# Four graph layers with attention, polynomial filtering, residuals and layer normalisation

A Trainium2 kernel in Tile, and a series of changes to it. Each change is traced through the code, then its result is given.

The kernel runs four graph layers over 4096 nodes of 128 features, keeps `x`, `xT` and the layer results in SBUF `state` tiles, and streams adjacency blocks through `chunk` tiles of the pool `ld`. In its last phase `tc.manual_schedule` keeps the code's order on PE, VectorE, ScalarE and Pool, and Python generators in `chains` and `pieces` decide what that order is. The attention layer goes through eight passes: `load` copies adjacency rows to the PSUM tile `ap`, `step` forms `tau` and `tau2` on VectorE and Pool, and `product` accumulates `den` and `num` on PE. `finish`, `layer3_blocks` and `layer3_product` of a finished pass are threaded between the steps of later passes. The waits and slots that Tile tracks for the tags `px`, `pp`, `den`, `num` and `a` order the engines.

## The inputs

The reference program's inputs, by name, type and shape:

~~~text
x: float32 [4096, 128]
adj: float32 [4096, 4096]
L0_gnn_W: float32 [128, 128]
L0_gnn_a: float32 [256, 1]
L1_gnn_W0: float32 [3, 128, 256]
L1_gnn_b0: float32 [256]
L1_gnn_W1: float32 [3, 256, 128]
L1_gnn_b1: float32 [128]
L2_gnn_weight: float32 [128, 128]
L2_gnn_att_src: float32 [1, 4, 32]
L2_gnn_att_dst: float32 [1, 4, 32]
L2_gnn_bias: float32 [128]
L3_gnn_W_self: float32 [128, 128]
L3_gnn_W_neigh: float32 [128, 128]
~~~

## The kernel

This version passes the check below. Parts that the changes do not touch are left out, as marked.

~~~python
from collections import deque
from contextlib import ExitStack
import numpy as np
import concourse.bass as bass
import concourse.tile as tile
from concourse import mybir
from concourse.masks import make_identity
from concourse._compat import with_exitstack
F32 = mybir.dt.float32
BF16 = mybir.dt.bfloat16
I32 = mybir.dt.int32
AF = mybir.ActivationFunctionType
ALU = mybir.AluOpType
AX = mybir.AxisListType
PSUM = bass.MemoryType.PSUM
P = 128
IB = 512
TB = IB // P
WB = 2 * IB
OWN, OWN4 = 704, 576
LN_EPS = 1e-5
ALPHA = 0.2
E_MAX = 60.0
GAP = 64.0
@with_exitstack
def adj_resnorm_d4(ctx: ExitStack, tc: tile.TileContext, x_in, xT_in, adj, adjT, w0g, w0gT, a0, w1a, b1a,
                   w1b, b1b, w2, w2T, att_src, att_dst, b2, w3s, w3n, out):
    nc = tc.nc
    N, F = x_in.shape
    NT = N // P
    NB = N // IB
    NW = N // WB
    HID = w1a.shape[2]
    HH = HID // P
    H = att_src.shape[1]
    FO = F // H
    const = ctx.enter_context(tc.tile_pool(name="const", bufs=1))
    state = ctx.enter_context(tc.tile_pool(name="state", bufs=1))
    small = ctx.enter_context(tc.tile_pool(name="small", bufs=3))
    def load_const(src, shape, name):
        t = const.tile(shape, F32, name=name)
        nc.scalar.dma_start(t, src)
        return t
    x = state.tile([P, NT, F], F32, name="x")
    xT = state.tile([P, N], F32, name="xT")
# ... lines 46 to 53 left out
    ATS = load_const(att_src.rearrange("o h f -> (h f) o"), [P, 1], "ATS")
    ATD = load_const(att_dst.rearrange("o h f -> (h f) o"), [P, 1], "ATD")
    B2R = load_const(b2.to_broadcast([P, F]), [P, F], "B2R")
    W2S = const.tile([P, F + H], F32, name="W2S")
    nc.scalar.dma_start(W2S[:, 0:F], w2T)
    W3 = const.tile([P, 2, F], F32, name="W3")
    nc.scalar.dma_start(W3[:, 0, :], w3n)
    nc.scalar.dma_start(W3[:, 1, :], w3s)
    ident = const.tile([P, P], F32, name="ident")
    make_identity(nc, ident)
    eps = const.tile([P, 1], F32, name="eps")
    nc.vector.memset(eps, LN_EPS)
    ones = const.tile([P, 1], F32, name="ones")
    nc.vector.memset(ones, 1.0)
    rdeg = const.tile([P, NT], F32, name="rdeg")
    mv = const.tile([P, NT, 2], F32, name="mv")
    es = const.tile([P, NT, H], F32, name="es")
    cs = const.tile([P, NT, H], F32, name="cs")
    deg = const.tile([P, NT, NW + 1], F32, name="deg")
    flag = const.tile([1, 1], I32, name="flag")
    WD = const.tile([P, 96], F32, name="WD")
    selD = const.tile([96, H, P], BF16, name="selD")
    def later_constants(psum, name):
        with tc.tile_pool(name="setup", bufs=1) as pool:
            att = pool.tile([P, 2, H], F32, name="att")
            nc.vector.memset(att, 0.0)
            for h in range(H):
                hp = slice(h * FO, (h + 1) * FO)
                nc.vector.tensor_copy(att[hp, 0, h:h + 1], ATS[hp, :])
                nc.vector.tensor_copy(att[hp, 1, h:h + 1], ATD[hp, :])
            nc.vector.memset(WD, 0.0)
            pw = psum.tile([P, 2, H], F32, name=name)
            nc.tensor.matmul(pw, W2, att.rearrange("p s h -> p (s h)"), start=True, stop=True)
            nc.vector.tensor_copy(W2S[:, F:F + H], pw[:, 0, :])
            for part in range(3):
                nc.vector.tensor_copy(WD[:, 32 * part:32 * part + H], pw[:, 1, :])
            rows = pool.tile([96, H], F32, name="rows")
            nc.vector.tensor_reduce(rows, ident[0:96, :].rearrange("p (q c) -> p c q", q=4)[:, 0:H, 0:3], AX.X, ALU.add)
            nc.vector.tensor_copy(selD, rows[:, :, None].to_broadcast([96, H, P]))
            nc.vector.tensor_tensor(W3[:, 1, :], W3[:, 1, :], ident, ALU.add)
            mean = pool.tile([P, P], F32, name="mean")
            nc.vector.memset(mean, 1.0 / F)
            pw = psum.tile([P, 2 * F], F32, name=name)
            nc.tensor.matmul(pw, mean, W3.rearrange("p s f -> p (s f)"), start=True, stop=True)
            nc.vector.tensor_sub(W3.rearrange("p s f -> p (s f)"), W3.rearrange("p s f -> p (s f)"), pw)
    def chunk(pool, src, ib, c, name="chunk"):
        t = pool.tile([P, TB, IB], F32, name=name)
        nc.sync.dma_start(t, src[ib, c])
        return t
    def transpose4(pool, name, src):
        p = pool.tile([P, TB, P], F32, name=name)
        for k in range(TB):
            nc.tensor.transpose(p[:, k, :], src(k), ident)
        return p
    def stats(r, t):
        st = small.tile([P, 6], F32, name="st")
        nc.vector.bn_stats(st, r)
        nc.vector.bn_aggr(mv[:, t, :], st)
    def normalize(r, ts):
        s = small.tile([P, len(ts)], F32, name="rstd")
        nc.scalar.activation(s, mv[:, ts[0]:ts[-1] + 1, 1], AF.Sqrt, bias=eps)
        nc.vector.reciprocal(s, s)
        for k, t in enumerate(ts):
            nc.vector.tensor_scalar(r[:, k, :], r[:, k, :], mv[:, t, 0:1], s[:, k:k + 1],
                                    op0=ALU.subtract, op1=ALU.mult)
    def normalize_x(g, pool, name):
        normalize(x[:, g * TB:(g + 1) * TB, :], range(g * TB, (g + 1) * TB))
        p = transpose4(pool, name, lambda k: x[:, g * TB + k, :])
        nc.scalar.copy(xT[:, g * IB:(g + 1) * IB], p.rearrange("p k i -> p (k i)"))
    def layer0_general(ps_acc, ps_tr, ps_mm):
        nc.scalar.dma_start(xT, xT_in)
        nc.scalar.dma_start(x, x_in.rearrange("(t p) f -> p t f", p=P))
        with tc.tile_pool(name="g0", bufs=1) as l0:
            hw = state.tile([P, NT, F], F32, name="hw", tag="v")
            ep = l0.tile([P, N], F32, name="ep")
            em = l0.tile([P, N], F32, name="em")
            with tc.tile_pool(name="g0a", bufs=2) as l0a, tc.tile_pool(name="g0ld", bufs=4) as ld:
                u = l0a.tile([P, NT, 2], F32, name="u", bufs=1)
                for g in range(NB):
                    blk = slice(g * IB, (g + 1) * IB)
                    pT = ps_acc.tile([P, IB], F32, name="pacc")
                    nc.tensor.matmul(pT, W0, xT[:, blk], start=True, stop=True)
                    hwT = l0a.tile([P, IB], F32, name="hwT")
                    nc.scalar.copy(hwT, pT)
                    pn = ps_mm.tile([P, TB, F], F32, name="pmm")
# ... lines 139 to 142 left out
                    pu = ps_tr.tile([P, TB, 2], F32, name="ptr")
# ... lines 144 to 146 left out
                up = l0a.tile([P, NT, 2, 3], BF16, name="up", bufs=1)
                un = l0a.tile([P, NT, 2, 3], BF16, name="un", bufs=1)
# ... lines 149 to 154 left out
                sel = l0a.tile([6, 2, P], F32, name="sel", bufs=1)
# ... lines 156 to 158 left out
                for ib in range(NB):
                    pe = ps_acc.tile([6, IB], F32, name="pacc")
                    for c in range(NB):
                        a = chunk(ld, adjT, ib, c)
                        pos = l0a.tile([P, TB, IB], BF16, name="pos")
                        neg = l0a.tile([P, TB, IB], BF16, name="neg")
# ... lines 165 to 172 left out
                    parts = l0a.tile([6, IB], F32, name="parts")
                    nc.scalar.copy(parts, pe)
                    for s, e in ((0, ep), (1, em)):
                        pb = ps_mm.tile([P, IB], F32, name="pmm")
# ... lines 177 to 180 left out
                lo = l0a.tile([P, 2], F32, name="lo", bufs=1)
# ... lines 182 to 186 left out
            with tc.tile_pool(name="g0r", bufs=2) as l0r:
                for t in range(NT):
                    a = l0r.tile([P, N], F32, name="arow")
                    nc.sync.dma_start(a.rearrange("p (w i) -> p w i", w=NW), adj[:, t // 2, :, t % 2, :].rearrange("w p i -> p w i"))
                    s = l0r.tile([P, N], F32, name="s")
                    m = small.tile([P, 1], F32, name="m")
                    mq = small.tile([P, 4], F32, name="mq")
                    nc.vector.scalar_tensor_tensor(s, a, 0.0, ep, op0=ALU.is_gt, op1=ALU.mult)
                    for h in range(4):
                        q = slice(h * N // 4, (h + 1) * N // 4)
                        sn = l0r.tile([P, N // 4], F32, name="sn")
# ... lines 198 to 202 left out
                    z = small.tile([P, 1], F32, name="zr")
# ... lines 204 to 206 left out
                    gT = l0r.tile([P, NT, P], F32, name="gT", bufs=1)
                    po = ps_acc.tile([P, F], F32, name="pacc")
# ... lines 209 to 217 left out
    def layer0(ld, ps_acc, ps_tr, ps_mm):
        with tc.tile_pool(name="l0", bufs=1) as l0, tc.tile_pool(name="l0w", bufs=2) as l0w, \
                tc.tile_pool(name="l0k", bufs=3) as l0k, \
                tc.tile_pool(name="ps_den", bufs=2, space=PSUM) as ps_den:
            hw = state.tile([P, NT, F], F32, name="hw", tag="v")
            numT = state.tile([P, N], F32, name="numT", tag="yn")
            edges = xT
            u = l0.tile([P, NT, 2], F32, name="u")
            both = l0.tile([P, NT, 32], BF16, name="both")
            xp = l0.tile([P, NT, 32], BF16, name="xp")
            e = l0.tile([P, NT], F32, name="e")
            xe = l0.tile([P, NT], F32, name="xe")
            den = l0.tile([P, NT], F32, name="den")
            bad = l0.tile([P, NB * NB + 2], F32, name="bad")
            sel = l0.tile([P, 2], F32, name="sel")
# ... lines 233 to 238 left out
            def split3(dst, col, v):
                for part in range(3):
                    nc.vector.tensor_copy(dst[:, :, col + part], v)
                    if part < 2:
                        nc.vector.tensor_sub(v, v, dst[:, :, col + part])
            WA = l0.tile([P, F + 2], F32, name="WA")
            pw = ps_mm.tile([P, 2], F32, name="pmm")
# ... lines 246 to 248 left out
            for g in range(NB):
                tb = slice(g * TB, (g + 1) * TB)
                for half in range(2):
                    two = slice(g * TB + 2 * half, g * TB + 2 * half + 2)
                    pn = ps_mm.tile([P, 2, F + 2], F32, name="pmm")
# ... lines 254 to 260 left out
            def masks(a):
                pos = l0w.tile([P, TB, IB], BF16, name="pos", bufs=4)
                nc.vector.tensor_scalar(pos, a, 0.0, None, op0=ALU.is_gt)
                return pos
            def edge_sums(pe, pos, j, wgt, first, last):
                for k in range(TB):
                    nc.tensor.matmul(pe[32 * k:32 * k + 32, :], wgt[:, j * TB + k, :], pos[:, k, :],
                                     start=first, stop=last)
            def columns(parts):
                pc = ps_tr.tile([P, TB, 2], F32, name="ptr")
                for k in range(TB):
                    nc.tensor.matmul(pc[:, k, :], parts[:, k * P:(k + 1) * P], sel, start=True, stop=True)
                return pc
            def product(p, j, a, first, last):
                for k in range(TB):
                    nc.tensor.matmul(p, hw[:, j * TB + k, :], a[:, k, :], start=first and k == 0,
                                     stop=last and k == TB - 1)
            def diagonal(i, p, pe, a, pos):
                product(p, i, a, i == 0, True)
                edge_sums(pe, pos, i, xp, True, True)
                nc.scalar.copy(numT[:, i * IB:(i + 1) * IB], p)
                nc.scalar.copy(edges[:, i * IB:(i + 1) * IB], pe)
            def add(i, p, pe):
                for acc, part in ((numT, p), (edges, pe)):
                    blk = acc[:, i * IB:(i + 1) * IB]
                    nc.vector.tensor_add(blk, part, blk)
            def above(i, kept):
                p = ps_acc.tile([P, IB], F32, name="pacc")
                pe = ps_mm.tile([P, IB], F32, name="pmm")
                for n, (j, a) in enumerate(kept):
                    edge_sums(pe, masks(a), j, xp, n == 0, n == len(kept) - 1)
                    product(p, j, a, n == 0, n == len(kept) - 1)
                add(i, p, pe)
            rest = None
            kept = {}
            for i in range(NB):
                tb = slice(i * TB, (i + 1) * TB)
                p = None
                pe = ps_den.tile([P, IB], F32, name="pden")
# ... lines 300 to 302 left out
                for n, j in enumerate(order):
# ... lines 304 to 311 left out
                    junk = l0w.tile([P, TB, IB], BF16, name="junk", bufs=1)
# ... lines 313 to 317 left out
                    if j <= i and p is None and n > 0:
                        p = ps_acc.tile([P, IB], F32, name="pacc")
# ... lines 320 to 326 left out
                parts = l0w.tile([P, IB], F32, name="parts")
# ... lines 328 to 343 left out
            def finish(i):
                tb = slice(i * TB, (i + 1) * TB)
                nc.vector.tensor_add(den[:, tb], columns(edges[:, i * IB:(i + 1) * IB])[:, :, 1], den[:, tb])
                z = small.tile([P, TB], F32, name="z")
                nc.vector.tensor_scalar_max(z, den[:, tb], 1e-27)
                nc.vector.reciprocal(z, z)
                nc.vector.scalar_tensor_tensor(z, den[:, tb], 0.0, z, op0=ALU.is_gt, op1=ALU.mult)
                q = transpose4(ps_tr, "ptr", lambda k: numT[:, (i * TB + k) * P:(i * TB + k + 1) * P])
                for k in range(TB):
                    t = i * TB + k
                    nc.vector.scalar_tensor_tensor(x[:, t, :], q[:, k, :], z[:, k:k + 1], x[:, t, :],
                                                   op0=ALU.mult, op1=ALU.add)
                    stats(x[:, t, :], t)
                normalize_x(i, ps_tr, "ptr")
# ... lines 358 to 361 left out
            for i in range(NB - 3):
                p = None
                for j in range(i + 3, NB):
                    a = chunk(ld, adjT, i, j)
                    if p is None:
                        p = ps_acc.tile([P, IB], F32, name="pacc")
                        pe = ps_den.tile([P, IB], F32, name="pden")
# ... lines 369 to 384 left out
            total = small.tile([P, 2], F32, name="total")
            nc.vector.tensor_reduce(total[:, 0:1], bad, AX.X, ALU.add)
            nc.vector.tensor_scalar(total[:, 1:2], total[:, 0:1], 0.0, None, op0=ALU.not_equal)
            pb = ps_mm.tile([1, 2], F32, name="pmm")
# ... lines 389 to 391 left out
    def network(usual):
        with ExitStack() as whole:
            enter = lambda **kw: whole.enter_context(tc.tile_pool(reuse_waits="tile", **kw))
            with ExitStack() as first, ExitStack() as l1h_pool:
                ps_acc, ps_tr, ps_mm = [first.enter_context(tc.tile_pool(name=n, bufs=2, space=PSUM, reuse_waits="tile"))
# ... lines 397 to 403 left out
                dv = state.tile([96, N], BF16, name="dv")
                l1w = l1h_pool.enter_context(tc.tile_pool(name="l1w", bufs=2, reuse_waits="tile"))
                l1h = l1h_pool.enter_context(tc.tile_pool(name="l1h", bufs=1, reuse_waits="tile"))
                W1A = l1h.tile([P, 3, HID], F32, name="W1A")
                nc.scalar.dma_start(W1A, w1a.rearrange("k p f -> p k f"))
                W1B = l1h.tile([P, 3 * HH, F], F32, name="W1B")
                nc.scalar.dma_start(W1B, w1b.rearrange("k (h p) f -> p (k h) f", p=P))
                def elu(dst, p, bias):
                    r = l1w.tile([P, IB], F32, name="elu_r")
                    n = l1w.tile([P, IB], F32, name="elu_n")
                    nc.scalar.activation(r, p, AF.Relu, bias=bias)
                    nc.vector.tensor_scalar(n, p, bias, 0.0, op0=ALU.add, op1=ALU.min)
                    nc.scalar.activation(n, n, AF.Exp)
                    nc.vector.scalar_tensor_tensor(dst, n, -1.0, r, op0=ALU.add, op1=ALU.add)
                def propagate(stationary, order=range(NB), beside=None):
                    for ib in range(NB):
                        p = ps_acc.tile([P, IB], F32, name="pacc")
                        for n, c in enumerate(order):
                            a = chunk(ld, adjT, ib, c)
                            for k in range(TB):
                                nc.tensor.matmul(p, stationary(c * TB + k), a[:, k, :], start=n == 0 and k == 0,
                                                 stop=n == NB - 1 and k == TB - 1)
                            if beside and n == 0:
                                beside(p, ib)
                        yield ib, slice(ib * IB, (ib + 1) * IB), p
                t1 = state.tile([P, NT, F], F32, name="t1", tag="yn")
                t1T = l1h.tile([P, N], F32, name="t1T")
                hT = l1h.tile([P, HH, N], F32, name="hT")
                wd = l1h.tile([P, HH, F], F32, name="wd")
                nc.vector.tensor_sub(wd, W1B[:, 0:HH, :], W1B[:, 2 * HH:3 * HH, :])
                w2x = l1h.tile([P, HH, F], F32, name="w2x")
# ... lines 435 to 439 left out
                v = state.tile([P, NT, F], F32, name="v")
                for ib, blk, p in propagate(lambda jt: t1[:, jt, :]):
                    t2T = l1w.tile([P, IB], F32, name="t2T")
                    nc.vector.scalar_tensor_tensor(t2T, p, 2.0, xT[:, blk], op0=ALU.mult, op1=ALU.subtract)
                    for hh in range(HH):
                        ph = ps_mm.tile([P, IB], F32, name="pmm")
# ... lines 446 to 448 left out
                    q = ps_tr.tile([P, TB, F], F32, name="ptr")
# ... lines 450 to 454 left out
                w = state.tile([P, NT, F], F32, name="w", tag="yn")
                h0T = xT
                def times_w1(p, ib):
                    for hh in range(HH):
                        nc.tensor.matmul(p, W1B[:, HH + hh, :], hT[:, hh, ib * IB:(ib + 1) * IB], start=False, stop=False)
                for ib, blk, p in propagate(lambda jt: v[:, jt, :], beside=times_w1):
                    lvT = l1w.tile([P, IB], F32, name="t2T")
# ... lines 462 to 464 left out
                    ph = ps_mm.tile([P, IB], F32, name="pmm")
# ... lines 466 to 472 left out
            hc = state.tile([P, NT, H, FO], F32, name="hc", tag="v")
            y = xT.rearrange("p (t f) -> p t f", f=F)
            first_sums = ExitStack()
            ps_first = first_sums.enter_context(tc.tile_pool(name="ps_first", bufs=1, space=PSUM, reuse_waits="tile"))
            l2w = enter(name="l2w", bufs=1)
            def block_end(ib, p):
                blk = slice(ib * IB, (ib + 1) * IB)
                tb = slice(ib * TB, (ib + 1) * TB)
                oT = l2w.tile([P, IB], F32, name="oT", tag="z")
                rn = l2w.tile([P, 2, IB], F32, name="rn", tag="nd")
                r, n = rn[:, 0, :], rn[:, 1, :]
                nc.vector.tensor_add(oT, p, h0T[:, blk])
                nc.vector.tensor_scalar(n, oT, B1B, 0.0, op0=ALU.add, op1=ALU.min)
                nc.scalar.activation(n, n, AF.Exp)
                nc.scalar.activation(r, oT, AF.Relu, bias=B1B)
                nc.vector.scalar_tensor_tensor(oT, n, -1.0, r, op0=ALU.add, op1=ALU.add)
                yield
                q = transpose4(ps_x, "px", lambda k: oT[:, k * P:(k + 1) * P])
                yield
                nc.vector.tensor_add(x[:, tb, :], q, x[:, tb, :])
                for t in range(ib * TB, (ib + 1) * TB):
                    stats(x[:, t, :], t)
                s = small.tile([P, TB], F32, name="rstd")
                m = small.tile([P, TB], F32, name="mean")
                nc.scalar.activation(s, mv[:, tb, 1], AF.Sqrt, bias=eps)
                nc.vector.reciprocal(s, s)
                nc.vector.scalar_tensor_tensor(m, mv[:, tb, 0], -1.0, s, op0=ALU.mult, op1=ALU.mult)
                for k in range(TB):
                    r = x[:, ib * TB + k, :]
                    nc.scalar.activation(r, r, AF.Identity, bias=m[:, k:k + 1], scale=s[:, k:k + 1])
                yield
                q = transpose4(ps_x, "px", lambda k: x[:, ib * TB + k, :])
                yield
                nc.scalar.copy(xT[:, blk], q.rearrange("p k i -> p (k i)"))
                nc.scalar.activation(m[:, 0:1], m[:, 0:1], AF.Exp, scale=0.0)
                nc.gpsimd.tensor_tensor(x[:, tb, :], x[:, tb, :], B2R[:, None, :].to_broadcast([P, TB, F]), ALU.add)
                for half in range(2):
                    two = slice(ib * TB + 2 * half, ib * TB + 2 * half + 2)
                    pn = ps_x.tile([P, 2, F + H], F32, name="px")
                    for k in range(2):
                        t = ib * TB + 2 * half + k
                        nc.tensor.matmul(pn[:, k, :], xT[:, t * P:(t + 1) * P], W2S, start=True, stop=True)
                    yield
                    nc.scalar.activation(cs[:, two, :], pn[:, :, F:F + H], AF.Exp, scale=0.2)
                    nc.scalar.activation(es[:, two, :], pn[:, :, F:F + H], AF.Exp, scale=0.8)
                    for k in range(2):
                        t = ib * TB + 2 * half + k
                        nc.vector.tensor_mul(hc[:, t], pn[:, k, 0:F].rearrange("p (h f) -> p h f", f=FO),
                                             cs[:, t, :][:, :, None].to_broadcast([P, H, FO]))
                ended.append(ib)
            def block_targets(ib):
                blk = slice(ib * IB, (ib + 1) * IB)
                pd = ps_x.tile([96, IB], F32, name="px")
                nc.tensor.matmul(pd, WD, xT[:, blk], start=True, stop=True)
                yield
                nc.scalar.activation(pd, pd, AF.Exp, scale=-0.8)
                nc.scalar.copy(dv[:, blk], pd)
                yield
                nc.vector.tensor_sub(pd, pd, dv[:, blk])
                nc.scalar.copy(dv[32:64, blk], pd[32:64, :])
                nc.scalar.copy(dv[64:96, blk], pd[64:96, :])
                nc.vector.tensor_sub(pd[64:96, :], pd[64:96, :], dv[64:96, blk])
                nc.scalar.copy(dv[64:96, blk], pd[64:96, :])
            def weights(nt, head, den):
                return cs[:, nt, head:head + 1].to_broadcast([P, FO]) if den else hc[:, nt, head, :]
            class Pass:
                def __init__(self, blocks, heads):
                    self.blocks, self.heads = blocks, heads
                    self.parts = [(h, b) for h in heads for b in blocks]
                    self.wide = len(blocks) == 2
                    self.mp, self.half = blocks[0] // 2, blocks[0] % 2
                    self.D, self.made = None, 0
                    self.sums = ps_nd
                def load(self, nt):
                    if self.wide:
                        if nt % 2 == 0:
                            self.a2 = ld.tile([P, 2, WB], F32, name="chunk")
                            nc.sync.dma_start(self.a2, adj[self.mp, nt // 2])
                        a = self.a2[:, nt % 2, :]
                        ap = ps_a[nt % len(ps_a)].tile([P, WB], F32, name="a")
                    else:
                        if nt % 4 == 0:
                            self.a2 = ld.tile([P, 2, WB], F32, name="chunk").rearrange("p r (t i) -> p r t i", t=2)
                            for r in range(2):
                                nc.sync.dma_start(self.a2[:, r], adj[self.mp, nt // 2 + r, :, :, self.half * IB:(self.half + 1) * IB])
                        if nt % 2 == 0:
                            self.ap2 = ps_a[nt // 2 % 2].tile([P, WB], F32, name="a").rearrange("p (t i) -> p t i", t=2)
                            s = self.mp + self.half
                            for k in range(2):
                                nc.scalar.activation(self.ap2[:, k, :], self.a2[:, nt // 2 % 2, k, :], AF.Copy,
                                                     accum_out=deg[:, nt + k, s:s + 1])
                        return self.a2[:, nt // 2 % 2, nt % 2, :], self.ap2[:, nt % 2, :]
                    nc.scalar.activation(ap, a, AF.Copy, accum_out=deg[:, nt, self.mp:self.mp + 1])
                    return a, ap
                def targets(self, parts=range(4)):
                    if self.D is None:
                        self.D = l2w.tile([P, 4, IB], F32, name="D", bufs=2)
                    size = 2 if self is passes[2] else 1
                    for some in (parts[i:i + size] for i in range(0, len(parts), size)):
                        ds = []
                        for q, (pool, name) in zip(some, ((ps_x, "px"), (ps_p, "pp"))):
                            head, block = self.parts[q]
                            ds.append(pool.tile([P, IB], F32, name=name))
                            nc.tensor.matmul(ds[-1], selD[:, head, :], dv[:, block * IB:(block + 1) * IB], start=True, stop=True)
                        yield
                        for q, d in zip(some, ds):
                            nc.scalar.copy(self.D[:, q, :], d)
                            self.made += 1
                def step(self, nt, a, ap):
                    assert self.made == 4
                    tau = l2w.tile([P, 4, IB], F32, name="tau", bufs=4)
                    tau2 = l2w.tile([P, 4, IB], F32, name="tau2", bufs=4)
                    n = 2 if self.wide else 1
                    flat = lambda t: t.rearrange("p q i -> p (q i)")
                    for q in range(0, 4, n):
                        head = self.parts[q][0]
                        nc.vector.scalar_tensor_tensor(flat(tau[:, q:q + n]), flat(self.D[:, q:q + n]),
                                                       es[:, nt, head:head + 1], ap, op0=ALU.max, op1=ALU.mult)
                    if self.wide:
                        t, t2 = flat(tau), flat(tau2)
                        only = self is passes[1] and layer1_done
                        nc.vector.tensor_tensor(t2[:, 0:OWN], t[:, 0:OWN], (a if only else ap)[:, 0:OWN], ALU.mult)
                        nc.gpsimd.tensor_tensor(t2[:, OWN:WB], t[:, OWN:WB], a[:, OWN:WB], ALU.mult)
                        nc.gpsimd.tensor_tensor(t2[:, WB:2 * WB], t[:, WB:2 * WB], a, ALU.mult)
                    else:
                        own = OWN4 // 2
                        rep = lambda v, q: v[:, None, :].to_broadcast([P, q, v.shape[1]])
                        nc.vector.tensor_tensor(tau2[:, 0:2, 0:own], tau[:, 0:2, 0:own], rep(ap[:, 0:own], 2), ALU.mult)
                        nc.gpsimd.tensor_tensor(tau2[:, 0:2, own:IB], tau[:, 0:2, own:IB], rep(a[:, own:IB], 2), ALU.mult)
                        nc.gpsimd.tensor_tensor(tau2[:, 2:4, :], tau[:, 2:4, :], rep(a, 2), ALU.mult)
                    return tau, tau2
                def product(self, is_den, nt, r):
                    if nt == 0 and is_den:
                        self.den = self.sums.tile([P, IB], F32, name="den")
                    elif nt == 0:
                        self.num = self.sums.tile([P, IB], F32, name="num")
                    acc = self.den if is_den else self.num
                    for q, (head, _) in enumerate(self.parts):
                        nc.tensor.matmul(acc[32 * q:32 * q + 32, :], weights(nt, head, is_den), r[:, q, :],
                                         start=nt == 0, stop=nt == NT - 1)
                    if nt == NT - 1:
                        if is_den:
                            self.nd = (acc3[:, 0:WB].rearrange("p (q i) -> p q i", q=2) if self is passes[1]
                                       else l2w.tile([P, 2, IB], F32, name="nd"))
                        nc.scalar.copy(self.nd[:, int(is_den), :], acc)
                def finish(self):
                    more = (ps_p, "pp") if self in passes[0:2] else (ps_nd, "den") if self is passes[-1] else None
                    turn = lambda pool, name, i: transpose4(pool, name, lambda k: self.nd[:, i, k * P:(k + 1) * P])
                    q = turn(ps_x, "px", 1)
                    if more:
                        qn = turn(*more, 0)
                    yield
                    rd = small.tile([P, TB, 4], F32, name="rd")
                    nc.vector.reciprocal(rd, q.rearrange("p k (g f) -> p k g f", f=FO)[:, :, :, 0])
                    if not more:
                        qn = turn(ps_x, "px", 0)
                        yield
                    z = l2w.tile([P, TB, 4, FO], F32, name="z")
                    nc.vector.tensor_mul(z.rearrange("p k q f -> p (k q) f"), qn.rearrange("p k (g f) -> p (k g) f", f=FO),
                                         rd.rearrange("p k g -> p (k g)")[:, :, None].to_broadcast([P, TB * 4, FO]))
                    n, f = len(self.blocks), slice(self.heads[0] * FO, (self.heads[-1] + 1) * FO)
                    for i, b in enumerate(self.blocks):
                        xb = x[:, b * TB:(b + 1) * TB, f].rearrange("p k (h f) -> p k h f", f=FO)
                        eng = nc.vector if self is passes[-1] else nc.gpsimd
                        eng.tensor_tensor(xb, z.rearrange("p k (h b) f -> p k h b f", b=n)[:, :, :, i, :], xb, ALU.add)
                    yield
            def layer3_blocks(blocks):
                yield
                s = small.tile([P, 2 * TB], F32, name="rstd2")
                for j, b in enumerate(blocks):
                    q = transpose4(ps_x, "px", lambda k: x[:, b * TB + k, :])
                    yield
                    xb = l2w.tile([P, TB, P], F32, name="xb", tag="z")
                    nc.scalar.copy(xb, q)
                    for t in range(b * TB, (b + 1) * TB):
                        stats(x[:, t, :], t)
                    sj = s[:, j * TB:(j + 1) * TB]
                    nc.scalar.activation(sj, mv[:, b * TB:(b + 1) * TB, 1], AF.Sqrt, bias=eps)
                    nc.vector.reciprocal(sj, sj)
                    final = b == NB - 1
                    qs = []
                    for half in range(2):
                        pool, name = ((ps_nd, "den") if final else (ps_p, "pp") if blocks[0] == 0 else (ps_x, "px"))
                        q = (pool if half else ps_x).tile([P, 2, 2, F], F32, name=name if half else "px")
                        for k in range(2):
                            nc.tensor.matmul(q[:, k].rearrange("p s f -> p (s f)"), xb[:, 2 * half + k, :],
                                             W3.rearrange("p s f -> p (s f)"), start=True, stop=True)
                        qs.append((half, q))
                        if half == 0 and (final or blocks[0] == 0):
                            continue
                        yield
                        for half, q, k in [(half, q, k) for half, q in qs for k in range(2)]:
                            t = b * TB + 2 * half + k
                            scale = sj[:, 2 * half + k:2 * half + k + 1]
                            nc.scalar.activation(y[:, t, :], q[:, k, 0, :], AF.Copy, scale=scale)
                            if final:
                                nc.vector.tensor_scalar_mul(x[:, t, :], q[:, k, 1, :], scale)
                            else:
                                nc.scalar.activation(x[:, t, :], q[:, k, 1, :], AF.Copy, scale=scale)
                        qs.clear()
            def layer3_product(blocks):
                first, last = blocks[0] == 0, blocks[-1] == NB - 1
                done = None
                for ib in range(NB):
                    parts = 2 if last and ib == NB - 1 else 1
                    n = IB // parts
                    for lo in range(0, IB, n):
                        blk = slice(ib * IB + lo, ib * IB + lo + n)
                        p = (ps_nd.tile([P, n], F32, name="num") if last and (ib + lo // n) % 2 else
                             ps_p.tile([P, n], F32, name="pp"))
                        for c in blocks:
                            if lo == 0:
                                a = chunk(ld, adjT, ib, c)
                            for k in range(TB):
                                end = c == blocks[-1] and k == TB - 1
                                nc.tensor.matmul(p, y[:, c * TB + k, :], a[:, k, lo:lo + n], start=c == blocks[0] and k == 0,
                                                 stop=end)
                                if done and k == 1:
                                    layer3_out(done)
                                    done = None
                                yield end
                        if first:
                            nc.scalar.copy(acc3[:, blk], p)
                        else:
                            nc.vector.tensor_add(acc3[:, blk], p, acc3[:, blk])
                        if last:
                            done = range((ib * IB + lo) // P, (ib * IB + lo + n) // P)
                        yield True
                if done:
                    layer3_out(done)
            def layer3_out(ts):
                q = ps_x.tile([P, len(ts), P], F32, name="px")
                o = l2w.tile([P, len(ts), F], F32, name="o", tag="tau", bufs=4)
# ... lines 706 to 711 left out
                s = small.tile([P, len(ts)], F32, name="rstd")
                m = small.tile([P, len(ts)], F32, name="mean")
# ... lines 714 to 717 left out
                for k in range(len(ts)):
                    if final and k == 0:
                        nc.vector.tensor_scalar(o[:, k, :], o[:, k, :], s[:, k:k + 1], m[:, k:k + 1], op0=ALU.mult, op1=ALU.add)
                    else:
                        nc.scalar.activation(o[:, k, :], o[:, k, :], AF.Identity, bias=m[:, k:k + 1], scale=s[:, k:k + 1])
                dma = nc.sync if final else nc.scalar
                dma.dma_start(out[ts[0] * P:(ts[-1] + 1) * P, :].rearrange("(k p) f -> p k f", p=P), o)
            acc3 = state.tile([P, N], F32, name="acc3", tag="yn")
            with tc.manual_schedule(engines={mybir.EngineType.PE, mybir.EngineType.DVE, mybir.EngineType.Activation,
                                             mybir.EngineType.Pool}):
                chains = deque()
                pieces = deque()
                behind = deque()
                ended = []
                layer1_done = []
                passes = [Pass([2 * mp, 2 * mp + 1], [2 * hp, 2 * hp + 1]) for mp in range(NW - 1) for hp in range(H // 2)]
                passes += [Pass([b], list(range(H))) for b in range(NB - 2, NB)]
                passes[0].sums = ps_first
                todo = deque((p, nt) for nt in range(NT) for p in passes[0:2])
                todo += [(p, nt) for p in passes[2:] for nt in range(NT)]
                ahead = None
                def one(queue):
                    while queue:
                        r = next(queue[0], None)
                        if r is not None or queue[0].gi_frame is not None:
                            return r
                        queue.popleft()
                    return True
                def start_product(blocks):
                    pieces.append(layer3_product(blocks))
                    return
                    yield
                def load():
                    nonlocal ahead
                    if todo and todo[0][0] is not passes[1]:
                        ahead = todo[0][0].load(todo[0][1])
                def step():
                    this, nt = todo.popleft()
                    assert nt // TB in ended
                    tau, tau2 = this.step(nt, *ahead)
                    behind.append((this, nt, tau, tau2))
                    if nt == NT - 1 and this is passes[0]:
                        chains.append(passes[2].targets())
                def num(this, nt, tau2):
                    this.product(False, nt, tau2)
                    if nt == NT - 1 and this is not passes[-1]:
                        if this is passes[0]:
                            first_sums.close()
                            ps_a.append(enter(name="ps_a2", bufs=1, space=PSUM))
                        chains.append(this.finish())
                        if this.heads[-1] == H - 1:
                            chains.append(layer3_blocks(this.blocks))
                            chains.append(start_product(this.blocks))
                            if this is passes[1]:
                                chains.append(block_targets(NB - 1))
                        later = passes.index(this) + 2
                        if 2 < later < len(passes):
                            chains.append(passes[later].targets())
                def products():
                    if len(behind) > 2:
                        this, nt, _, tau2 = behind.popleft()
                        num(this, nt, tau2)
                    this, nt, tau, tau2 = behind.popleft()
                    this.product(True, nt, tau)
                    num(this, nt, tau2)
                    this, nt, tau, _ = behind[0]
                    this.product(True, nt, tau)
                for ib in range(NB):
                    early = ib == 1
                    p = ps_nd.tile([P, IB], F32, name="num") if early else ps_p.tile([P, IB], F32, name="pp")
                    cuts = [0, 2, 4, 6, 8] if ib < 4 else [0, 1, 2, 4, 5, 6, 8] if ib < 6 else [0, 2, 4, 5, 6, 8]
                    for first, last in zip(cuts, cuts[1:]):
                        ks = [(c, k) for c in range(first, last) for k in range(TB)]
                        for n, (c, k) in enumerate(ks):
# ... lines 792 to 795 left out
                            if k == 0:
                                a = chunk(ld, adjT, ib, c)
                            nc.tensor.matmul(p, w[:, c * TB + k, :], a[:, k, :], start=c == 0 and k == 0,
                                             stop=c == NB - 1 and k == TB - 1)
                            if n + 1 in (len(ks) // 2, len(ks)) or ib <= 2 and k % 2:
                                one(chains)
                        if last == NB:
                            end = block_end(ib, p)
                            next(end)
                            chains.append(end)
                            if ib < NB - 1:
                                chains.append(block_targets(ib))
                            if ib < 2:
                                chains += [this.targets(range(ib, 4, 2)) for this in passes[0:2]]
                        if ib > 2:
                            products()
                load()
                layer1_done.append(True)
                credit = 0.0
                wait = False
                while todo:
                    step()
                    if wait:
                        wait = bool(pieces) and not one(pieces)
                    held = NB - 1 not in ended
                    if not held:
                        load()
                    if todo[0] == (passes[1], NT - 1):
                        while passes[2].made < 4:
                            one(chains)
                    one(chains)
                    if held:
# ... lines 828 to 834 left out
                    credit = min(credit + (2.0 if todo and todo[0][0].wide else 3.4), 6.0) if pieces else 0.0
                    while credit >= 1.0 and pieces and not wait:
                        credit -= 1.0
                        wait = one(pieces)
# ... lines 839 to 853 left out
def kernel(x, adj, L0_gnn_W, L0_gnn_a, L1_gnn_W0, L1_gnn_b0, L1_gnn_W1, L1_gnn_b1, L2_gnn_weight,
# ... lines 855 to 857 left out
    x, adj = np.asarray(x), np.asarray(adj)
    def blocks(v, rows, cols):
        return v.reshape(v.shape[0] // rows, rows // P, P, v.shape[1] // cols, cols).transpose(3, 0, 2, 1, 4)
    column_blocks = lambda v: np.asarray(v).reshape(-1, P).T
# ... lines 862 to 870 left out
    for name, value in host.items():
        v = np.ascontiguousarray(value)
        arrays[f"in_{name}"] = v
        args.append(nc.dram_tensor(f"in_{name}", v.shape, mybir.dt.from_np(v.dtype), kind="ExternalInput").ap())
    args.append(nc.dram_tensor("out_0", x.shape, mybir.dt.from_np(x.dtype), kind="ExternalOutput").ap())
# ... lines 876 to 880 left out
~~~

## The check

Each version is built for the chip and then run in the instruction-level simulator with its race detector on. The run must end, and the outputs must be finite and agree with the reference within bounds. A version can fail by a data race (a PSUM bank conflict among them), a semaphore race, a deadlock, NaN or inf, wrong values, a read of memory that it has not written, or a refusal by the build. The simulator fills memory that was never written with NaN and refuses most reads of bytes that still belong to an earlier tile. Tile gives a tile its slot at its first write; tiles of one tag take their slots in the order in which the code first writes them, while other ready work may be reordered; a deadlock over slots is found when the kernel is built.

## Change 1, to the kernel above

~~~diff
--- before.py
+++ after.py
@@ -567,7 +567,7 @@
                 def targets(self, parts=range(4)):
                     if self.D is None:
                         self.D = l2w.tile([P, 4, IB], F32, name="D", bufs=2)
-                    size = 2 if self is passes[2] else 1
+                    size = 2 if self in passes[2:4] else 1
                     for some in (parts[i:i + size] for i in range(0, len(parts), size)):
                         ds = []
                         for q, (pool, name) in zip(some, ((ps_x, "px"), (ps_p, "pp"))):
@@ -590,7 +590,7 @@
                                                        es[:, nt, head:head + 1], ap, op0=ALU.max, op1=ALU.mult)
                     if self.wide:
                         t, t2 = flat(tau), flat(tau2)
-                        only = self is passes[1] and layer1_done
+                        only = self is passes[1] and NB - 1 in ended
                         nc.vector.tensor_tensor(t2[:, 0:OWN], t[:, 0:OWN], (a if only else ap)[:, 0:OWN], ALU.mult)
                         nc.gpsimd.tensor_tensor(t2[:, OWN:WB], t[:, OWN:WB], a[:, OWN:WB], ALU.mult)
                         nc.gpsimd.tensor_tensor(t2[:, WB:2 * WB], t[:, WB:2 * WB], a, ALU.mult)
@@ -729,7 +729,6 @@
                 pieces = deque()
                 behind = deque()
                 ended = []
-                layer1_done = []
                 passes = [Pass([2 * mp, 2 * mp + 1], [2 * hp, 2 * hp + 1]) for mp in range(NW - 1) for hp in range(H // 2)]
                 passes += [Pass([b], list(range(H))) for b in range(NB - 2, NB)]
                 passes[0].sums = ps_first
@@ -810,7 +809,6 @@
                         if ib > 2:
                             products()
                 load()
-                layer1_done.append(True)
                 credit = 0.0
                 wait = False
                 while todo:
~~~

The change makes `targets` of `passes[3]` build its `D` two parts at a time through `px` and `pp`, and makes `step` switch `passes[1]` from `ap` to `a` once `NB - 1 in ended`. Two things are to be checked: whether `ps_p` has a free `pp` slot whenever those targets write one beside `layer3_product`, and whether `ap` stays valid for every `passes[1]` step that reads it.

When `passes[1]` ends, `num` appends `layer3_blocks`, `start_product`, `block_targets(NB - 1)` and the targets of `passes[3]` to `chains`. `start_product` yields nothing and `block_targets` yields twice, so the targets begin two calls of `one(chains)` after `layer3_product` enters `pieces`. In between, a draw adds 2.0 credits and issues two matmuls of `p`; even two draws leave four of its eight unissued. The Trainium skill's PSUM page gives 8 banks: two `a` tiles take four, `den` and `num` two, so `px` and `pp` have one each.

The second matmul of the pair wants the one `pp` slot, which `p` holds. `p` gives it up after `nc.scalar.copy(acc3[:, blk], p)`, the copy needs the remaining matmuls, and these stand behind the pair on PE, whose order `tc.manual_schedule` keeps. The circle is closed.

`load` acts only when `todo[0][0] is not passes[1]`, and every `passes[1]` step already reads `ap` in `scalar_tensor_tensor`, so `ap` stays valid. The build stops at the `pp` slot.

Verdict: it deadlocks.

Result: the version deadlocked.

~~~text
DeadlockException: Deadlock detected!
Tile pp_5965 (needed by I-5966, InstMatmult from kernel.py::576) is waiting for a slot of tag 'pp' (without tag= or offset=, a tile's tag is its name) of pool 'ps_p' (bufs=1); all of that tag's slots are held by pp_5943.
Tile chunk_6099 (needed by I-6100, InstDMACopy from kernel.py::550) is waiting for a slot of tag 'chunk' (without tag= or offset=, a tile's tag is its name) of pool 'ld' (bufs=5); all of that tag's slots are held by chunk_5944, chunk_5974, chunk_6020, chunk_6040, chunk_6060.
If the tiles on a line above must be live at the same time, raise bufs= for their tag or give some of them another tag.
  line 874, in kernel: with tile.TileContext(nc) as tc:
~~~

## Change 2, to the kernel above

This one passes the check and is taken as given; a later change starts from it.

~~~diff
--- before.py
+++ after.py
@@ -590,7 +590,7 @@
                                                        es[:, nt, head:head + 1], ap, op0=ALU.max, op1=ALU.mult)
                     if self.wide:
                         t, t2 = flat(tau), flat(tau2)
-                        only = self is passes[1] and layer1_done
+                        only = self is passes[1] and NB - 1 in ended
                         nc.vector.tensor_tensor(t2[:, 0:OWN], t[:, 0:OWN], (a if only else ap)[:, 0:OWN], ALU.mult)
                         nc.gpsimd.tensor_tensor(t2[:, OWN:WB], t[:, OWN:WB], a[:, OWN:WB], ALU.mult)
                         nc.gpsimd.tensor_tensor(t2[:, WB:2 * WB], t[:, WB:2 * WB], a, ALU.mult)
@@ -729,7 +729,6 @@
                 pieces = deque()
                 behind = deque()
                 ended = []
-                layer1_done = []
                 passes = [Pass([2 * mp, 2 * mp + 1], [2 * hp, 2 * hp + 1]) for mp in range(NW - 1) for hp in range(H // 2)]
                 passes += [Pass([b], list(range(H))) for b in range(NB - 2, NB)]
                 passes[0].sums = ps_first
@@ -810,7 +809,6 @@
                         if ib > 2:
                             products()
                 load()
-                layer1_done.append(True)
                 credit = 0.0
                 wait = False
                 while todo:
~~~

## Change 3, on top of change 2

This one passes the check and is taken as given; a later change starts from it.

~~~diff
--- before.py
+++ after.py
@@ -567,7 +567,7 @@
                 def targets(self, parts=range(4)):
                     if self.D is None:
                         self.D = l2w.tile([P, 4, IB], F32, name="D", bufs=2)
-                    size = 2 if self is passes[2] else 1
+                    size = 2 if self in passes[2:4] else 1
                     for some in (parts[i:i + size] for i in range(0, len(parts), size)):
                         ds = []
                         for q, (pool, name) in zip(some, ((ps_x, "px"), (ps_p, "pp"))):
@@ -590,8 +590,7 @@
                                                        es[:, nt, head:head + 1], ap, op0=ALU.max, op1=ALU.mult)
                     if self.wide:
                         t, t2 = flat(tau), flat(tau2)
-                        only = self is passes[1] and NB - 1 in ended
-                        nc.vector.tensor_tensor(t2[:, 0:OWN], t[:, 0:OWN], (a if only else ap)[:, 0:OWN], ALU.mult)
+                        nc.vector.tensor_tensor(t2[:, 0:OWN], t[:, 0:OWN], ap[:, 0:OWN], ALU.mult)
                         nc.gpsimd.tensor_tensor(t2[:, OWN:WB], t[:, OWN:WB], a[:, OWN:WB], ALU.mult)
                         nc.gpsimd.tensor_tensor(t2[:, WB:2 * WB], t[:, WB:2 * WB], a, ALU.mult)
                     else:
@@ -616,19 +615,14 @@
                                        else l2w.tile([P, 2, IB], F32, name="nd"))
                         nc.scalar.copy(self.nd[:, int(is_den), :], acc)
                 def finish(self):
-                    more = (ps_p, "pp") if self in passes[0:2] else (ps_nd, "den") if self is passes[-1] else None
-                    turn = lambda pool, name, i: transpose4(pool, name, lambda k: self.nd[:, i, k * P:(k + 1) * P])
-                    q = turn(ps_x, "px", 1)
-                    if more:
-                        qn = turn(*more, 0)
+                    q = transpose4(ps_x, "px", lambda k: self.nd[:, 1, k * P:(k + 1) * P])
                     yield
                     rd = small.tile([P, TB, 4], F32, name="rd")
                     nc.vector.reciprocal(rd, q.rearrange("p k (g f) -> p k g f", f=FO)[:, :, :, 0])
-                    if not more:
-                        qn = turn(ps_x, "px", 0)
-                        yield
+                    q = transpose4(ps_x, "px", lambda k: self.nd[:, 0, k * P:(k + 1) * P])
+                    yield
                     z = l2w.tile([P, TB, 4, FO], F32, name="z")
-                    nc.vector.tensor_mul(z.rearrange("p k q f -> p (k q) f"), qn.rearrange("p k (g f) -> p (k g) f", f=FO),
+                    nc.vector.tensor_mul(z.rearrange("p k q f -> p (k q) f"), q.rearrange("p k (g f) -> p (k g) f", f=FO),
                                          rd.rearrange("p k g -> p (k g)")[:, :, None].to_broadcast([P, TB * 4, FO]))
                     n, f = len(self.blocks), slice(self.heads[0] * FO, (self.heads[-1] + 1) * FO)
                     for i, b in enumerate(self.blocks):
@@ -650,18 +644,14 @@
                     nc.scalar.activation(sj, mv[:, b * TB:(b + 1) * TB, 1], AF.Sqrt, bias=eps)
                     nc.vector.reciprocal(sj, sj)
                     final = b == NB - 1
-                    qs = []
                     for half in range(2):
-                        pool, name = ((ps_nd, "den") if final else (ps_p, "pp") if blocks[0] == 0 else (ps_x, "px"))
-                        q = (pool if half else ps_x).tile([P, 2, 2, F], F32, name=name if half else "px")
+                        q = (ps_nd.tile([P, 2, 2, F], F32, name="den") if final and half else
+                             ps_x.tile([P, 2, 2, F], F32, name="px"))
                         for k in range(2):
                             nc.tensor.matmul(q[:, k].rearrange("p s f -> p (s f)"), xb[:, 2 * half + k, :],
                                              W3.rearrange("p s f -> p (s f)"), start=True, stop=True)
-                        qs.append((half, q))
-                        if half == 0 and (final or blocks[0] == 0):
-                            continue
                         yield
-                        for half, q, k in [(half, q, k) for half, q in qs for k in range(2)]:
+                        for k in range(2):
                             t = b * TB + 2 * half + k
                             scale = sj[:, 2 * half + k:2 * half + k + 1]
                             nc.scalar.activation(y[:, t, :], q[:, k, 0, :], AF.Copy, scale=scale)
@@ -669,7 +659,6 @@
                                 nc.vector.tensor_scalar_mul(x[:, t, :], q[:, k, 1, :], scale)
                             else:
                                 nc.scalar.activation(x[:, t, :], q[:, k, 1, :], AF.Copy, scale=scale)
-                        qs.clear()
             def layer3_product(blocks):
                 first, last = blocks[0] == 0, blocks[-1] == NB - 1
                 done = None
@@ -767,8 +756,6 @@
                         if this.heads[-1] == H - 1:
                             chains.append(layer3_blocks(this.blocks))
                             chains.append(start_product(this.blocks))
-                            if this is passes[1]:
-                                chains.append(block_targets(NB - 1))
                         later = passes.index(this) + 2
                         if 2 < later < len(passes):
                             chains.append(passes[later].targets())
@@ -802,8 +789,7 @@
                             end = block_end(ib, p)
                             next(end)
                             chains.append(end)
-                            if ib < NB - 1:
-                                chains.append(block_targets(ib))
+                            chains.append(block_targets(ib))
                             if ib < 2:
                                 chains += [this.targets(range(ib, 4, 2)) for this in passes[0:2]]
                         if ib > 2:
~~~

## Change 4, to the kernel above

~~~diff
--- before.py
+++ after.py
@@ -624,11 +624,10 @@
                     yield
                     rd = small.tile([P, TB, 4], F32, name="rd")
                     nc.vector.reciprocal(rd, q.rearrange("p k (g f) -> p k g f", f=FO)[:, :, :, 0])
-                    if not more:
-                        qn = turn(ps_x, "px", 0)
-                        yield
+                    q = transpose4(ps_x, "px", lambda k: self.nd[:, 0, k * P:(k + 1) * P])
+                    yield
                     z = l2w.tile([P, TB, 4, FO], F32, name="z")
-                    nc.vector.tensor_mul(z.rearrange("p k q f -> p (k q) f"), qn.rearrange("p k (g f) -> p (k g) f", f=FO),
+                    nc.vector.tensor_mul(z.rearrange("p k q f -> p (k q) f"), q.rearrange("p k (g f) -> p (k g) f", f=FO),
                                          rd.rearrange("p k g -> p (k g)")[:, :, None].to_broadcast([P, TB * 4, FO]))
                     n, f = len(self.blocks), slice(self.heads[0] * FO, (self.heads[-1] + 1) * FO)
                     for i, b in enumerate(self.blocks):
~~~

The change makes `finish` transpose `self.nd[:, 0]` into a `px` tile and yield for every pass, and multiply from that tile, while the earlier `qn` transposes remain. Two things are to be checked: whether the `pp` and `den` slots taken by the unread `qn` are released for their next tiles, and whether the second `px` tile can follow the first once `rd` has been computed.

`finish` still writes `qn` where `more` is set: a `pp` tile for `passes[0:2]`, a `den` tile for `passes[-1]`. Its only accessors are now four PE transposes, so Tile frees the slot after them with no reader to wait for. The paired targets of `passes[2]` are over by then, forced by `while passes[2].made < 4`, and the `layer3_product` of `passes[1]` takes `pp` only from `start_product`, queued behind `finish`. The last pass's `den` sum was copied to `self.nd[:, 1]`, which `q` reads first. Both slots come back.

The first `px` tile has one reader, `nc.vector.reciprocal`, written in the code before the second `transpose4`. The reciprocal waits for transposes that PE has already passed; PE then waits for the reciprocal, and no wait runs back. `chains` serves one generator at a time, so no other chain claims `px` in between. For `passes[1]`, `self.nd` lies in `acc3`, which `layer3_product` overwrites only after `finish` has ended. The new `q` holds `self.nd[:, 0]`, the numerator that `tensor_mul` needs.

Verdict: it passes the check.

Result: the version passed the check.

## Change 5, on top of change 3

~~~diff
--- before.py
+++ after.py
@@ -718,6 +718,7 @@
                 pieces = deque()
                 behind = deque()
                 ended = []
+                layer1_done = []
                 passes = [Pass([2 * mp, 2 * mp + 1], [2 * hp, 2 * hp + 1]) for mp in range(NW - 1) for hp in range(H // 2)]
                 passes += [Pass([b], list(range(H))) for b in range(NB - 2, NB)]
                 passes[0].sums = ps_first
@@ -789,12 +790,14 @@
                             end = block_end(ib, p)
                             next(end)
                             chains.append(end)
-                            chains.append(block_targets(ib))
+                            if ib < NB - 1:
+                                chains.append(block_targets(ib))
                             if ib < 2:
                                 chains += [this.targets(range(ib, 4, 2)) for this in passes[0:2]]
                         if ib > 2:
                             products()
                 load()
+                layer1_done.append(True)
                 credit = 0.0
                 wait = False
                 while todo:
~~~

The change restores `layer1_done` as a list that is filled after the block loop, and queues `block_targets(ib)` in that loop only for `ib < NB - 1`. Two things are to be checked: whether the `NB - 1` block of `dv` is written before the last pass's `targets` reads it, and whether the shorter queue in `chains` still delivers every `D` before the `step` that asserts `self.made == 4`.

`dv` is written by `block_targets`, one block of 512 columns per call. `NB` is 8, as `cuts` ends at 8 and `last == NB` closes a block, so `if ib < NB - 1` queues blocks 0 to 6. The version it starts from has no other call for block 7: `num` appends only `finish`, `layer3_blocks`, `start_product` and targets. Columns 3584 to 4095 of `dv` have no writer. Six wide passes cover blocks 0 to 5, then come `Pass([6])` and `Pass([7])`; the targets of the latter read `dv[:, block * IB:(block + 1) * IB]` with `block` 7 in four matmuls. That is a read of never-written SBUF.

`made` counts the copies into `D`, whatever `dv` holds. Those targets are queued when `passes[5]` ends, behind 3 yields of `finish` and 7 of `layer3_blocks`, with 4 of their own: 14 against the 32 steps of `passes[6]`. The assertion holds, and `layer1_done` has no reader. The build goes through, and the run fails at the first matmul on block 7 of `dv`.

Verdict: it reads memory that it has not written, or goes out of bounds.

Result: the version read memory that it had not written, or went out of bounds.

~~~text
RuntimeError: Attempt to read data for sbuf tensor dv_2032 (id: 336) accessed memory that's uninitialized
~~~
